# A change to a kernel

A Trainium2 kernel in Tile for eight cores. Each change is traced through the code before it is run; then its result is given, and at the end why.

## The inputs

From the reference program:

~~~python
kernel_name = 'mk_conv_seq_d2_conv_nchw256_7e3a4a'
~~~

The reference program's inputs, by name, type and shape, before any split over the cores:

~~~text
x: bfloat16 [2, 256, 64, 64]
L0_conv_mask: bfloat16 [2, 1, 32, 32]
L0_conv_Wq: bfloat16 [256, 256]
L0_conv_bq: bfloat16 [256]
L0_conv_Wk: bfloat16 [256, 256]
L0_conv_bk: bfloat16 [256]
L0_conv_Wv: bfloat16 [256, 256]
L0_conv_bv: bfloat16 [256]
L0_conv_Wf: bfloat16 [256, 512]
L0_conv_bf: bfloat16 [256]
L1_conv_qkv_w: bfloat16 [256, 768]
L1_conv_qkv_b: bfloat16 [768]
L1_conv_out_w: bfloat16 [256, 256]
L1_conv_out_b: bfloat16 [256]
L1_conv_ca_w1: bfloat16 [256, 64]
L1_conv_ca_b1: bfloat16 [64]
L1_conv_ca_w2: bfloat16 [64, 256]
L1_conv_ca_b2: bfloat16 [256]
L1_conv_sa_w1: bfloat16 [64, 4, 7, 7]
L1_conv_sa_b1: bfloat16 [64]
L1_conv_bn1_g: bfloat16 [64]
L1_conv_bn1_b: bfloat16 [64]
L1_conv_bn1_m: bfloat16 [64]
L1_conv_bn1_v: bfloat16 [64]
L1_conv_sa_w2: bfloat16 [256, 1, 7, 7]
L1_conv_sa_b2: bfloat16 [256]
L1_conv_bn2_g: bfloat16 [256]
L1_conv_bn2_b: bfloat16 [256]
L1_conv_bn2_m: bfloat16 [256]
L1_conv_bn2_v: bfloat16 [256]
~~~

## The kernel

This version passes the check below.

~~~python
import numpy as np
import concourse.bass as bass
from concourse import mybir
BF = mybir.dt.bfloat16
F32 = mybir.dt.float32
F16 = mybir.dt.float16
U16 = mybir.dt.uint16
ACTF = mybir.ActivationFunctionType
ALU = mybir.AluOpType
AX = mybir.AxisListType
EALL = ("core_a", "core_b", "hbm")
def input_shard_spec():
    spec = {"L1_conv_sa_w1": (EALL, None, None, None), "L1_conv_sa_w2": (EALL, None, None, None)}
    for n in ("sa_b1", "bn1_g", "bn1_b", "bn1_m", "bn1_v", "sa_b2", "bn2_g", "bn2_b", "bn2_m", "bn2_v"):
        spec["L1_conv_" + n] = (EALL,)
    return spec
EXP_A, EXP_H, EXP_K = 5.145103251417542e-06, 249.64432627785365, 0.6810701335507963
def _resize_matrix():
    r = np.zeros((64, 32), np.float32)
    for o in range(64):
        s = (o + 0.5) / 2 - 0.5
        i0 = int(np.floor(s))
        f = s - i0
        for i, w in ((i0, 1 - f), (i0 + 1, f)):
            r[o, min(max(i, 0), 31)] += w
    return r
def kernel(tc, ins, outs):
    nc = tc.nc
    out = outs[0]
    pe, act, dve, pool_e, sp = nc.tensor, nc.scalar, nc.vector, nc.gpsimd, nc.sync
    GROUPS = [list(range(8))]
    import ml_dtypes
    rT = np.ascontiguousarray(_resize_matrix().T)
    ident_d = nc.inline_tensor(np.eye(128, dtype=ml_dtypes.bfloat16), name="ident_c")
    rtb_d = nc.inline_tensor(rT.astype(ml_dtypes.bfloat16), name="rtb_c")
    jm_d = nc.inline_tensor(np.tile(np.repeat(np.eye(4, dtype=np.float32), 16, axis=0), (2, 1)), name="jm_c")
    nid_d = nc.inline_tensor((-np.eye(128)).astype(ml_dtypes.bfloat16), name="nid_c")
    def dap(h, offset, dims):
        return bass.AP(tensor=h, offset=offset, ap=[list(d) for d in dims])
    from contextlib import ExitStack
    with ExitStack() as es:
        cst = es.enter_context(tc.sbuf_pool(name="cst", bufs=1))
        wrk = es.enter_context(tc.sbuf_pool(name="wrk", bufs=1))
        ps = es.enter_context(tc.psum_pool(name="ps", bufs=1))
        drm = es.enter_context(tc.tile_pool(name="drm", bufs=1, space=bass.MemoryType.DRAM))
        def psS(dt=F32, shape=(128, 2, 512)):
            return ps.tile(list(shape), dt, name="S", tag="S", bufs=3)
        pid = nc.sync.partition_id()
        ident = cst.tile([128, 128], BF, name="ident")
        sp.dma_start(out=ident[:], in_=ident_d[:, :])
        wraw = {}
        def load_w(n, cols, eng):
            t = cst.tile([128, 2, cols], BF, name="raw_" + n)
            eng.dma_start(out=t[:], in_=ins["L0_conv_" + n][:, :].rearrange("(t p) c -> p t c", p=128))
            wraw[n] = t
        xo = {}
        def load_xo(b):
            t = cst.tile([128, 2, 512], BF, name=f"xo{b}")
            sp.dma_start(
                out=t[:],
                in_=ins["x"][b, :, bass.ds(pid * 8, 8), :].rearrange("(t p) h w -> p t (h w)", p=128),
            )
            xo[b] = t
        load_w("Wk", 256, act)
        load_xo(0)
        load_w("Wv", 256, act)
        load_w("Wq", 256, act)
        x00 = cst.tile([128, 2, 1024], BF, name="x00")
        sp.dma_start(out=x00[:], in_=ins["x"][0, :, 0:16, :].rearrange("(t p) h w -> p t (h w)", p=128))
        load_xo(1)
        def vec(n, eng=pool_e, cols=2, p=128, pre="L1_conv_"):
            t = cst.tile([p, cols], BF, name="v_" + n)
            eng.dma_start(out=t[:], in_=ins[pre + n][:].rearrange("(t p) -> p t", p=p), allow_slow_non_contiguous=True)
            return t
        bk = vec("bk", pre="L0_conv_")
        bq = vec("bq", pre="L0_conv_")
        L = {}
        def late_loads():
            L["bv"] = vec("bv", pre="L0_conv_")
            L["bfv"] = vec("bf", pre="L0_conv_")
            load_w("Wf", 512, pool_e)
            maskb = cst.tile([32, 2, 32], BF, name="maskb")
            pool_e.dma_start(out=maskb[:], in_=ins["L0_conv_mask"][:, 0, :, :].rearrange("b i j -> i b j"))
            rtb = cst.tile([32, 64], BF, name="rtb")
            pool_e.dma_start(out=rtb[:], in_=rtb_d[:, :])
            nident = cst.tile([128, 128], BF, name="nident")
            pool_e.dma_start(out=nident[:], in_=nid_d[:, :])
            rto = cst.tile([32, 8], BF, name="rto")
            sp.dma_start(out=rto[:], in_=rtb_d[:, bass.ds(pid * 8, 8)], allow_slow_non_contiguous=True)
            def load_kxn(n, cols, kt=2, p=128):
                t = cst.tile([p, kt, cols], BF, name="w_" + n)
                pool_e.dma_start(out=t[:], in_=ins["L1_conv_" + n][:, :].rearrange("(t p) c -> p t c", p=p))
                return t
            L.update(maskb=maskb, rtb=rtb, nident=nident, rto=rto)
            L["ca1"] = load_kxn("ca_w1", 64)
            L["ca2"] = load_kxn("ca_w2", 256, kt=1, p=64)
            L["wqkv"] = load_kxn("qkv_w", 768)
            L["wout"] = load_kxn("out_w", 256)
            L["cab1"] = vec("ca_b1", cols=1, p=64)
            L["cab2"] = vec("ca_b2")
            L["bqkv"] = vec("qkv_b", cols=6)
            L["bout"] = vec("out_b")
        wT = {}
        def tr_w(n, kt):
            p_ = psS(BF, (128, 2, 1024))
            t = cst.tile([128, kt, 256], BF, name="T_" + n)
            pv = p_[:].rearrange("p a b -> p (a b)")
            for kc in range(kt):
                for ot in range(2):
                    k = kc * 2 + ot
                    pe.transpose(pv[:, k * 128:(k + 1) * 128], wraw[n][:, ot, kc * 128:(kc + 1) * 128], ident[:])
            dve.tensor_copy(t[:].rearrange("p a b -> p (a b)"), pv[:, :kt * 256])
            wT[n] = t
        KT, VT, QT = {}, {}, {}
        QSC = float(256.0 / np.log(2.0) / np.sqrt(32.0))
        ESC = float(np.log(2.0) / 256.0)
        KG = {(b, ct): cst.tile([128, 8, 512], BF, name=f"KG{b}{ct}", tag=f"KG{b}{ct}", bufs=1) for b in range(2) for ct in range(2)}
        VG = {(b, ct): cst.tile([128, 8, 512], BF, name=f"VG{b}{ct}", tag=f"VG{b}{ct}", bufs=1) for b in range(2) for ct in range(2)}
        own = {}
        def load_k(ct, head=False):
            p_ = psS()
            t = cst.tile([128, 1024], BF, name=f"K0{ct}")
            for hf in range(2):
                for kc in range(2):
                    pe.matmul(p_[:, hf, :], lhsT=wT["Wk"][:, kc, ct * 128:(ct + 1) * 128],
                              rhs=x00[:, kc, hf * 512:(hf + 1) * 512], start=(kc == 0), stop=(kc == 1))
                if head:
                    act.activation(t[:, hf * 512:(hf + 1) * 512], p_[:, hf, :], ACTF.Identity, bias=bkf[:, ct:ct + 1])
            if not head:
                dve.tensor_scalar(t[:], p_[:].rearrange("p a b -> p (a b)"), bk[:, ct:ct + 1], None, op0=ALU.add)
            KT[ct] = t
        def own_k(b):
            p_ = psS()
            for ct in range(2):
                for kc in range(2):
                    pe.matmul(p_[:, ct, :], lhsT=wT["Wk"][:, kc, ct * 128:(ct + 1) * 128],
                              rhs=xo[b][:, kc, :], start=(kc == 0), stop=(kc == 1))
            for ct in range(2):
                t = cst.tile([128, 512], BF, name=f"ko{ct}", tag=f"ko{ct}", bufs=2)
                dve.tensor_scalar(t[:], p_[:, ct, :], bk[:, ct:ct + 1], None, op0=ALU.add)
                own["K", b, ct] = t
        def own_v(b):
            p_ = psS(F32, (128, 4, 256))
            for tt in range(4):
                for kc in range(2):
                    pe.matmul(p_[:, tt, :], lhsT=xo[b][:, kc, tt * 128:(tt + 1) * 128],
                              rhs=wT["Wv"][:, kc, :], start=(kc == 0), stop=(kc == 1))
            for ct in range(2):
                t = cst.tile([128, 4, 128], BF, name=f"vo{ct}", tag=f"vo{ct}", bufs=2)
                dve.tensor_copy(t[:], p_[:, :, ct * 128:(ct + 1) * 128])
                own["V", b, ct] = t
        def share(b):
            order = [(G, k, ct) for ct in range(2) for G, k in ((KG, "K"), (VG, "V"))]
            with tc.collective(replica_groups=GROUPS, shared_outs=[G[b, ct][:] for G, k, ct in order], sems=4) as cc:
                inc = []
                for i, (G, k, ct) in enumerate(order):
                    src = own[k, b, ct]
                    inc.append(cc.remote_dma_broadcast_einops(
                        G[b, ct][:], src[:] if k == "K" else src[:].rearrange("p a c -> p (a c)"),
                        remote_sem=cc.sems[i], repeat="R p f -> S p R f"))
                for i, (G, k, ct) in enumerate(order):
                    cc.wait_inc(cc.sems[i], inc[i], acquire=[G[b, ct][:]])
        def k_tile(b, ct, kt, h):
            r = slice(32 * h, 32 * h + 32)
            if b == 0 and kt < 8:
                return KT[ct][r, kt * 128:(kt + 1) * 128]
            return KG[b, ct][r, kt // 4, (kt % 4) * 128:(kt % 4 + 1) * 128]
        def v_tile(b, ct, kt, h):
            c = slice(h * 32, h * 32 + 32)
            if b == 0 and kt < 8:
                return VT[ct][:, kt, c]
            return VG[b, ct][:, kt // 4, (kt % 4) * 128 + h * 32:(kt % 4) * 128 + h * 32 + 32]
        def load_q(b):
            p_ = psS()
            for ct in range(2):
                for kc in range(2):
                    pe.matmul(p_[:, ct, :], lhsT=wT["Wq"][:, kc, ct * 128:(ct + 1) * 128],
                              rhs=xo[b][:, kc, :], start=(kc == 0), stop=(kc == 1))
            t = cst.tile([128, 2, 512], BF, name=f"Q{b}")
            for ct in range(2):
                dve.tensor_scalar(t[:, ct, :], p_[:, ct, :], bq[:, ct:ct + 1], QSC, op0=ALU.add, op1=ALU.mult)
            QT[b] = t
        def load_v(ct):
            p_ = psS(F32, (128, 8, 128))
            for tt in range(8):
                for kc in range(2):
                    pe.matmul(p_[:, tt, :], lhsT=x00[:, kc, tt * 128:(tt + 1) * 128],
                              rhs=wT["Wv"][:, kc, ct * 128:(ct + 1) * 128], start=(kc == 0), stop=(kc == 1))
            t = cst.tile([128, 8, 128], BF, name=f"V0{ct}")
            dve.tensor_copy(t[:], p_[:])
            VT[ct] = t
        ones = cst.tile([128, 32], BF, name="ones")
        dve.memset(ones[:], 1.0)
        Ss, Ps, OD, Fz = {}, {}, {}, {}
        def qk(b, ct, kt, warm):
            Ss[b, ct, kt] = [psS() for _ in range(2)]
            if warm:
                pe.matmul(Ss[b, ct, kt][0][:, 0, 0:256], lhsT=ident[:], rhs=xo[0][:, 0, 0:256], start=True, stop=True)
            for h in range(4):
                pe.matmul(Ss[b, ct, kt][h // 2][:, h % 2, :],
                          lhsT=k_tile(b, ct, kt, h),
                          rhs=QT[b][32 * h:32 * h + 32, ct, :], start=True, stop=True)
        clk = {"act": 0.0, "dve": 0.0}
        half_b = []
        ready = {}
        def dve_cost(t):
            clk["dve"] = max(clk["dve"], clk["act"]) + t
        def exp_b(u, y, f, P, part):
            fh = f[:].bitcast(F16)
            if part == 0:
                dve.tensor_tensor(fh, fh, fh, op=ALU.mult)
            elif part == 1:
                dve.tensor_scalar(fh, fh, EXP_K, None, op0=ALU.add)
            else:
                dve.tensor_tensor(P[:].rearrange("p a b -> p (a b)"), fh, P[:].rearrange("p a b -> p (a b)"), op=ALU.mult)
                ready[u] = clk["dve"] + 1.0
        def flush_b():
            if half_b:
                args = half_b.pop()
                for part in range(3):
                    exp_b(*args, part)
        def exp_dve(u, S, P):
            y = wrk.tile([128, 1024], U16, name="ey", tag="ey", bufs=2)
            f = wrk.tile([128, 1024], U16, name="ef", tag="ef", bufs=2)
            steps = [
                lambda: dve.tensor_scalar(y[:], S[:].rearrange("p a b -> p (a b)"), 32512.0, 0.0,
                                          op0=ALU.add, op1=ALU.max),
                lambda: dve.tensor_scalar(f[:], y[:], 0xFF, None, op0=ALU.bitwise_and),
                lambda: dve.tensor_scalar(P[:].bitcast(U16).rearrange("p a b -> p (a b)"), y[:], 1, 0x7F80,
                                          op0=ALU.logical_shift_right, op1=ALU.bitwise_and),
                lambda: dve.tensor_scalar(f[:].bitcast(F16), f[:], EXP_H, float(np.sqrt(EXP_A)),
                                          op0=ALU.add, op1=ALU.mult),
            ]
            dve_cost(3.9)
            for i, g in enumerate(steps):
                g()
            half_b.append((u, y, f, P))
            flush_b()
        def ex(b, ct, kt, on_dve):
            u = (b, ct, kt)
            Ps[u] = []
            ready[u] = clk["act"]
            for c in range(2):
                t = wrk.tile([128, 2, 512], BF, name="P", tag="P", bufs=12)
                Ps[u].append(t)
                if c == 1 and on_dve:
                    ready[u] = None
                    exp_dve(u, Ss[u][c], t)
                else:
                    act.activation(t[:], Ss[u][c][:], ACTF.Exp, scale=ESC)
                    clk["act"] += 0.904
            del Ss[u]
        navs = {}
        def av(b, ct, kt):
            i = navs.get((b, ct), 0)
            navs[b, ct] = i + 1
            if i == 0:
                OD[b, ct] = (ps.tile([128, 512], F32, name="O", tag="O", bufs=1),
                             ps.tile([128, 512], F32, name="D", tag="D", bufs=1))
            O, D = OD[b, ct]
            P = Ps.pop((b, ct, kt))
            for h in range(4):
                pe.matmul(O[32 * h:32 * h + 32, :],
                          lhsT=v_tile(b, ct, kt, h),
                          rhs=P[h // 2][:, h % 2, :], start=(i == 0), stop=(i == 31))
            for h in range(4):
                pe.matmul(D[32 * h:32 * h + 32, :], lhsT=ones[:], rhs=P[h // 2][:, h % 2, :],
                          start=(i == 0), stop=(i == 31))
            if i == 31:
                rec = wrk.tile([128, 512], F32, name="rec", tag="rec", bufs=1)
                f = cst.tile([128, 512], BF, name=f"F{b}{ct}")
                if (b, ct) == (1, 1):
                    dve.reciprocal(rec[:], D[:])
                    dve.tensor_tensor(f[:], O[:], rec[:], op=ALU.mult)
                else:
                    dc = wrk.tile([128, 512], F32, name="dc", tag="dc", bufs=1)
                    oc = wrk.tile([128, 512], F32, name="oc", tag="oc", bufs=1)
                    dve.tensor_copy(dc[:], D[:])
                    dve.tensor_copy(oc[:], O[:])
                    dve.reciprocal(rec[:], dc[:])
                    dve.tensor_tensor(f[:], oc[:], rec[:], op=ALU.mult)
                    dve_cost(5.5)
                Fz[b, ct] = f
        M = {}
        conv = {}
        def setup_bias():
            bff = cst.tile([128, 2], F32, name="bff")
            p_ = psS()
            for ot in range(2):
                for kc in range(2):
                    pe.matmul(p_[:, 0, ot:ot + 1], lhsT=wT["Wf"][:, 2 + kc, ot * 128:(ot + 1) * 128],
                              rhs=L["bv"][:, kc:kc + 1], start=(kc == 0), stop=(kc == 1))
            dve.tensor_tensor(bff[:], p_[:, 0, 0:2], L["bfv"][:], op=ALU.add)
            conv["bff"] = bff
            bo = cst.tile([128, 2], F32, name="bo2")
            p2 = psS()
            for ot in range(2):
                for kc in range(2):
                    pe.matmul(p2[:, 0, ot:ot + 1], lhsT=L["wout"][:, kc, ot * 128:(ot + 1) * 128],
                              rhs=L["bqkv"][:, 4 + kc:5 + kc], start=(kc == 0), stop=(kc == 1))
            dve.tensor_tensor(bo[:], p2[:, 0, 0:2], L["bout"][:], op=ALU.add)
            conv["bo"] = bo
            c2h = cst.tile([128, 2], F32, name="c2h")
            dve.tensor_scalar(c2h[:], L["cab2"][:], 0.5, None, op0=ALU.mult)
            conv["c2h"] = c2h
            c1f = cst.tile([64, 1], F32, name="c1f")
            dve.tensor_copy(c1f[:], L["cab1"][:])
            conv["c1f"] = c1f
            bqks = cst.tile([128, 6], F32, name="bqks")
            dve.tensor_scalar(bqks[:, 0:2], L["bqkv"][:, 0:2], 0.125, None, op0=ALU.mult)
            dve.tensor_copy(bqks[:, 2:6], L["bqkv"][:, 2:6])
            conv["bqks"] = bqks
        def setup_mask(b):
            p_ = psS()
            pe.matmul(p_[0:32, 0, 0:8], lhsT=L["maskb"][:, b, :], rhs=L["rto"][:], start=True, stop=True)
            t1 = wrk.tile([32, 8, 128], BF, name="t1", tag="oc", bufs=1)
            dve.tensor_copy(t1[:], p_[0:32, 0, 0:8].unsqueeze(2).broadcast_to([32, 8, 128]))
            p2 = psS()
            for r in range(8):
                pe.matmul(p2[:, 0, r * 64:(r + 1) * 64], lhsT=t1[:, r, :], rhs=L["rtb"][:], start=True, stop=True)
            m = cst.tile([128, 512], BF, name=f"m{b}")
            dve.tensor_copy(m[:], p2[:, 0, :])
            M[b] = m
        l1d = drm.tile([4, 8, 7, 128], BF, name="l1d")
        l2d = drm.tile([2, 4, 7, 128, 4], BF, name="l2d")
        def bvec(n, p):
            t = cst.tile([128, p], BF, name="b_" + n + str(p))
            pool_e.dma_start(out=t[:], in_=dap(ins["L1_conv_" + n], 0, [[0, 128], [1, p]]))
            return t
        cs = {}
        def inv0(v, p, cols, nm):
            tv = cst.tile([p, cols], F32, name="iv_" + nm)
            dve.tensor_scalar(tv[:], v, 1e-5, None, op0=ALU.add)
            hm = cst.tile([p, cols], F32, name="ih_" + nm)
            pool_e.memset(hm[:], -0.5)
            tp = cst.tile([p, cols], F32, name="ip_" + nm)
            pool_e.tensor_tensor(tp[:], tv[:], hm[:], op=ALU.pow)
            cs["inv", nm] = tp
        def setup_conv_0():
            raw1 = cst.tile([32, 7, 7], BF, name="raw1")
            pool_e.dma_start(out=raw1[:], in_=ins["L1_conv_sa_w1"][:, :, :, :].rearrange("i j y x -> (i j) y x"))
            raw2 = cst.tile([8, 4, 7, 7], BF, name="raw2")
            pool_e.dma_start(out=raw2[:], in_=ins["L1_conv_sa_w2"][:, 0, :, :].rearrange("(i j) y x -> i j y x", j=4))
            for n, d, shp in (("bn1_v", [[1, 8], [0, 4], [1, 1]], [32, 1]), ("bn2_v", [[4, 8], [1, 4]], [8, 4]),
                              ("bn1_g", [[1, 8], [0, 4], [1, 1]], [32, 1]), ("bn2_g", [[4, 8], [1, 4]], [8, 4])):
                t = cst.tile(shp, BF, name="s_" + n)
                pool_e.dma_start(out=t[:], in_=dap(ins["L1_conv_" + n], 0, d), allow_slow_non_contiguous=True)
                cs[n] = t
            cs["v1"] = {n: bvec(n, 8) for n in ("bn1_v", "bn1_g", "bn1_m", "bn1_b", "sa_b1")}
            cs["v2"] = {n: bvec(n, 32) for n in ("bn2_v", "bn2_g", "bn2_m", "bn2_b", "sa_b2")}
            jm = cst.tile([128, 4], F32, name="jm")
            pool_e.dma_start(out=jm[:], in_=jm_d[:, :])
            cs["jm"] = jm
            cs["raw"] = raw1, raw2
            for b in range(2):
                for t in range(2):
                    X = cst.tile([128, 8, 70], BF, name=f"X{b}{t}")
                    pool_e.memset(X[:], 0.0)
                    conv["X", b, t] = X
                Y = cst.tile([128, 4, 70], BF, name=f"Y{b}")
                pool_e.memset(Y[:], 0.0)
                conv["Y", b] = Y
        def setup_conv_1():
            raw1, raw2 = cs["raw"]
            l1 = cst.tile([32, 7, 128], BF, name="l1")
            l2 = cst.tile([8, 7, 128, 4], BF, name="l2", tag="KG00", bufs=1)
            pool_e.memset(l1[:], 0.0)
            pool_e.memset(l2[:], 0.0)
            cs["l"] = raw1, raw2, l1, l2
            inv0(cs["bn1_v"][:], 32, 1, "1")
            inv0(cs["bn2_v"][:], 8, 4, "2")
            inv0(cs["v1"]["bn1_v"][:], 128, 8, "b1")
            for n, v in cs["v2"].items():
                t = wrk.tile([128, 8, 4], F32, name="sel", tag="sel", bufs=2)
                dve.tensor_tensor(t[:], v[:].rearrange("p (i j) -> p i j", j=4),
                                  cs["jm"][:].unsqueeze(1).broadcast_to([128, 8, 4]), op=ALU.mult)
                t2 = cst.tile([128, 8], F32, name="sel_" + n)
                dve.tensor_reduce(t2[:], t[:], axis=AX.X, op=ALU.add)
                cs["v2"][n] = t2
            inv0(cs["v2"]["bn2_v"][:], 128, 8, "b2")
        def setup_conv_2():
            raw1, raw2, l1, l2 = cs["l"]
            sc = {}
            for nm, g in (("1", "bn1_g"), ("2", "bn2_g")):
                sc[nm] = cst.tile(list(cs[g].shape), F32, name="ii_" + nm)
                dve.tensor_tensor(sc[nm][:], cs["inv", nm][:], cs[g][:], op=ALU.mult)
            i2 = sc["2"]
            dve.tensor_scalar(l1[:, :, 60:67], raw1[:].rearrange("p y x -> p x y"), sc["1"][:, 0:1], None, op0=ALU.mult)
            for dy in range(7):
                dve.tensor_tensor(l2[:, :, 66 - dy, :], raw2[:, :, dy, :].rearrange("p j x -> p x j"),
                                  i2[:].unsqueeze(1).broadcast_to([8, 7, 4]), op=ALU.mult)
            for i in range(8):
                sp.dma_start(out=l1d[:, i, :, :], in_=l1[4 * i:4 * i + 4, :, :])
            for i in range(8):
                sp.dma_start(out=l2d[i % 2, i // 2], in_=l2[i:i + 1])
            def bias(k, cols):
                vd = cs[f"v{k}"]
                t = cst.tile([128, cols], F32, name=f"cb{k}")
                iv = cst.tile([128, cols], F32, name=f"ci{k}")
                dve.tensor_tensor(iv[:], cs["inv", f"b{k}"][:], vd[f"bn{k}_g"][:], op=ALU.mult)
                dve.tensor_tensor(t[:], vd[f"sa_b{k}"][:], vd[f"bn{k}_m"][:], op=ALU.subtract)
                dve.tensor_tensor(t[:], t[:], iv[:], op=ALU.mult)
                dve.tensor_tensor(t[:], t[:], vd[f"bn{k}_b"][:], op=ALU.add)
                b1 = cst.tile([128, 4], F32, name=f"cbs{k}")
                for par in range(2):
                    q_ = slice(par * 64, par * 64 + 64)
                    dve.tensor_scalar(b1[q_, :], t[q_, :].rearrange("p (i a) -> p a i", a=2)[:, par, :],
                                      1.0 if k == 1 else 0.5, None, op0=ALU.mult)
                return b1
            conv["b1"] = bias(1, 8)
            conv["b2h"] = bias(2, 8)
        def setup_conv_3():
            l1h, o1 = l1d[:].tensor, l1d[:].offset
            for t in range(2):
                T = cst.tile([128, 8, 7, 64], BF, name=f"T1{t}", tag=f"KG0{t}", bufs=1)
                for a in range(2):
                    sp.dma_start(
                        out=T[a * 64:a * 64 + 64].rearrange("p i x r -> p (i x) r"),
                        in_=dap(l1h, o1 + (t * 2 + a) * 8 * 7 * 128, [[1, 64], [128, 56], [1, 64]]))
                conv["T1", t] = T
            conv["T2"] = [cst.tile([128, 2, 7, 4, 64], BF, name=f"T2{i}", tag=f"VG0{i}", bufs=1) for i in range(2)]
        def setup_conv_4(ip):
            l2h, o2 = l2d[:].tensor, l2d[:].offset
            T = wrk.tile([128, 7, 256], BF, name="T2r", tag="T2r", bufs=1)
            for par in range(2):
                sp.dma_start(out=T[par * 64:par * 64 + 64, :, :],
                             in_=dap(l2h, o2 + (par * 4 + ip) * 3584, [[4, 64], [512, 7], [1, 256]]))
            for q in range(4):
                pool_e.tensor_copy(
                    conv["T2"][ip // 2][:, ip % 2, :, q, :].rearrange("p x (j rb) -> p x j rb", j=4),
                    T[:].rearrange("p x (rb q j) -> p x q j rb", q=4, j=4)[:, :, q, :, :])
        st = {}
        nF = [0]
        def halves(b, dt=F32, n=512):
            if b == 0:
                p_ = psS(dt, (128, 2, n))
                return [p_[:, 0, :], p_[:, 1, :]]
            r = []
            for _ in range(2):
                tag = ("S", "O", "S", "D", "S")[nF[0] % 5]
                nF[0] += 1
                r.append(ps.tile([128, n], dt, name=tag, tag=tag, bufs=3 if tag == "S" else 1)[:])
            return r
        def pair(b, nm, shape, dt=BF):
            return [wrk.tile(shape, dt, name=f"{nm}_{i}", tag=f"{nm}_{i}", bufs=1)[:] for i in range(2)]
        def t_fuse(b):
            p_ = halves(b)
            for ot in range(2):
                pe.matmul(p_[ot], lhsT=L["nident"][:], rhs=xo[b][:, ot, :], start=True, stop=False)
                for kc in range(2):
                    pe.matmul(p_[ot], lhsT=wT["Wf"][:, kc, ot * 128:(ot + 1) * 128], rhs=xo[b][:, kc, :],
                              start=False, stop=False)
            for ot in range(2):
                for kc in range(2):
                    pe.matmul(p_[ot], lhsT=wT["Wf"][:, 2 + kc, ot * 128:(ot + 1) * 128], rhs=Fz[b, kc][:],
                              start=False, stop=(kc == 1))
            d = pair(b, "d", [128, 512])
            y0 = pair(b, "y0", [128, 512])
            for ot in range(2):
                dve.scalar_tensor_tensor(d[ot], p_[ot], conv["bff"][:, ot:ot + 1], M[b][:], op0=ALU.add, op1=ALU.mult)
                dve.tensor_tensor(
                    y0[ot].rearrange("p (w r c) -> p r w c", w=8, r=8),
                    d[ot].rearrange("p (r w c) -> p r w c", r=8, w=8),
                    xo[b][:, ot, :].rearrange("p (r w c) -> p r w c", r=8, w=8), op=ALU.add)
            st["y0", b] = y0
        def t_ca1(b):
            p_ = halves(b)[0]
            for kc in range(2):
                pe.matmul(p_[0:64, :], lhsT=L["ca1"][:, kc, :], rhs=st["y0", b][kc], start=(kc == 0), stop=(kc == 1))
            h = wrk.tile([64, 512], BF, name="h", tag="h", bufs=1)
            if b == 1:
                act.activation(h[:], p_[0:64, :], ACTF.Relu, bias=conv["c1f"][:, 0:1])
            else:
                dve.tensor_scalar(h[:], p_[0:64, :], L["cab1"][:, 0:1], 0.0, op0=ALU.add, op1=ALU.max)
            st["h", b] = h
        def t_ca2(b):
            p_ = halves(b)
            for ot in range(2):
                pe.matmul(p_[ot], lhsT=L["ca2"][:, 0, ot * 128:(ot + 1) * 128], rhs=st["h", b][:], start=True, stop=True)
            a = pair(b, "d", [128, 512])
            x1 = pair(b, "x1", [128, 512])
            for ot in range(2):
                act.activation(a[ot], p_[ot], ACTF.Tanh, bias=conv["c2h"][:, ot:ot + 1], scale=0.5)
                dve.tensor_scalar(a[ot], a[ot], 0.5, 0.5, op0=ALU.mult, op1=ALU.add)
                dve.tensor_tensor(x1[ot], a[ot], st["y0", b][ot], op=ALU.mult)
            st["x1", b] = x1
        def t_qk(b, w):
            p_ = halves(b)
            for hp in range(2):
                for kc in range(2):
                    pe.matmul(p_[hp], lhsT=L["wqkv"][:, kc, (w * 2 + hp) * 128:(w * 2 + hp + 1) * 128],
                              rhs=st["x1", b][kc], start=(kc == 0), stop=(kc == 1))
            t = pair(b, f"qk{w}", [128, 512])
            for hp in range(2):
                c = w * 2 + hp
                sc = 0.125 if w == 0 else 1.0
                if b == 1 and hp == 1:
                    act.activation(t[hp], p_[hp], ACTF.Identity, bias=conv["bqks"][:, c:c + 1], scale=sc)
                else:
                    dve.tensor_scalar(t[hp], p_[hp], L["bqkv"][:, c:c + 1], sc, op0=ALU.add, op1=ALU.mult)
            st["qk", b, w] = t
        def t_v(b):
            p_ = halves(b)
            for wp in range(4):
                for kc in range(2):
                    pe.matmul(p_[wp // 2][:, (wp % 2) * 256:(wp % 2) * 256 + 256],
                              lhsT=st["x1", b][kc][:, wp * 128:(wp + 1) * 128],
                              rhs=L["wqkv"][:, kc, 512:768], start=(kc == 0), stop=(kc == 1))
            t = pair(b, "v1", [128, 512])
            for i in range(2):
                cp = act.copy if b == 1 else dve.tensor_copy
                cp(t[i], p_[i])
            st["v", b] = t
        def t_s(b):
            p_ = halves(b)
            q, k = st["qk", b, 0], st["qk", b, 1]
            for hp in range(2):
                for wp in range(4):
                    for w2 in range(2):
                        for h2 in range(2):
                            tok = slice((wp * 2 + w2) * 64, (wp * 2 + w2 + 1) * 64)
                            c = (hp * 4 + wp) * 64
                            pe.matmul(p_[h2][w2 * 64:w2 * 64 + 64, c:c + 64], lhsT=q[hp][h2 * 64:h2 * 64 + 64, tok],
                                      rhs=k[hp][h2 * 64:h2 * 64 + 64, tok], start=True, stop=True)
            mx = pair(b, "mx", [128, 8], F32)
            sx = pair(b, "sx", [128, 8, 64], F32)
            e = pair(b, "e", [128, 8, 64])
            sm = pair(b, "sm", [128, 8], F32)
            rc = pair(b, "rc", [128, 8], F32)
            pv = [p_[h].rearrange("p (g k) -> p g k", k=64) for h in range(2)]
            def sub(h):
                dve.tensor_reduce(mx[h], pv[h], axis=AX.X, op=ALU.max)
                dve.tensor_tensor(sx[h], pv[h], mx[h].unsqueeze(2).broadcast_to([128, 8, 64]), op=ALU.subtract)
                act.activation(e[h], sx[h], ACTF.Exp)
            def nrm(h):
                dve.tensor_reduce(sm[h], e[h], axis=AX.X, op=ALU.add)
                dve.reciprocal(rc[h], sm[h])
                eng = pool_e if (b == 1 and h == 0) else dve
                eng.tensor_tensor(e[h], e[h], rc[h].unsqueeze(2).broadcast_to([128, 8, 64]), op=ALU.mult)
            sub(0)
            sub(1)
            nrm(0)
            nrm(1)
            st["e", b] = e
        def t_tr(b):
            p_ = halves(b, BF, 1024)
            e = st["e", b]
            for g in range(16):
                for w2 in range(2):
                    s = slice(w2 * 64, w2 * 64 + 64)
                    pe.transpose(p_[w2][s, g * 64:(g + 1) * 64], e[g // 8][s, g % 8, :], ident[s, s])
            t = []
            for w2 in range(2):
                s = slice(w2 * 64, w2 * 64 + 64)
                pt = wrk.tile([128, 1024], BF, name=f"pt{w2}", tag=f"pt{w2}", bufs=1)
                cp = act.copy if (b == 1 and w2 == 1) else dve.tensor_copy
                cp(pt[s, :], p_[w2][s, :])
                t.append(pt)
            st["pt", b] = t
        def t_av(b):
            p_ = halves(b)
            pt, v = st["pt", b], st["v", b]
            for hp in range(2):
                for wp in range(4):
                    for h2 in range(2):
                        for w2 in range(2):
                            g = h2 * 8 + hp * 4 + wp
                            c = (hp * 4 + wp) * 64
                            s = slice(w2 * 64, w2 * 64 + 64)
                            h = hp * 2 + h2
                            vc = (wp % 2) * 256 + h * 64
                            pe.matmul(p_[w2][h2 * 64:h2 * 64 + 64, c:c + 64], lhsT=v[wp // 2][s, vc:vc + 64],
                                      rhs=pt[w2][s, g * 64:(g + 1) * 64], start=True, stop=True)
            t = wrk.tile([128, 8, 2, 64], BF, name="ob", tag="ob", bufs=1)
            for w2 in range(2):
                cp = act.copy if (b == 1 and w2 == 1) else dve.tensor_copy
                cp(t[:, :, w2, :], p_[w2].rearrange("p (g q) -> p g q", q=64))
            st["ob", b] = t
        recv = {b: [drm.tile([8, 2, 8, 512], BF, name=f"recv{b}{ct}") for ct in range(2)] for b in range(2)}
        def t_out(b):
            p_ = halves(b)
            ob = st["ob", b][:].rearrange("p (hp g) w q -> p hp (g w q)", hp=2)
            for ot in range(2):
                pe.matmul(p_[ot], lhsT=ident[:], rhs=st["x1", b][ot], start=True, stop=False)
                for kc in range(2):
                    pe.matmul(p_[ot], lhsT=L["wout"][:, kc, ot * 128:(ot + 1) * 128], rhs=ob[:, kc, :],
                              start=False, stop=(kc == 1))
            for ot in range(2):
                x2 = wrk.tile([128, 512], BF, name=f"x2{ot}", tag=f"x2{ot}", bufs=2)
                o_ = x2[:].rearrange("p (r w c) -> p w r c", r=8, w=8)
                i_ = p_[ot].rearrange("p (w r c) -> p w r c", w=8, r=8)
                if b == 1 and ot == 1:
                    act.activation(o_, i_, ACTF.Identity, bias=conv["bo"][:, ot:ot + 1])
                else:
                    dve.tensor_scalar(o_, i_, conv["bo"][:, ot:ot + 1], None, op0=ALU.add)
                st["x2", b, ot] = x2
        def t_xch(b):
            with tc.collective(replica_groups=GROUPS, shared_outs=[recv[b][0][:], recv[b][1][:]], sems=2) as cc:
                for ct in range(2):
                    inc = cc.remote_dma_broadcast_einops(
                        recv[b][ct][:], st["x2", b, ct][:], remote_sem=cc.sems[ct],
                        rearrange="R (a S i) f -> S i a R f", sizes=dict(a=2, i=8))
                    cc.wait_inc(cc.sems[ct], inc, acquire=[recv[b][ct][:]])
            qs = (sp, act) if b == 1 else (sp, sp)
            for ct in range(2):
                qs[ct].dma_start(
                    out=conv["X", b, ct][:, :, 3:67],
                    in_=recv[b][ct][:].rearrange("i a R (r w) -> (a R r) i w", r=8))
            X2 = wrk.tile([128, 4, 256], BF, name="X2", tag="X2", bufs=1)
            for ct in range(2):
                for par in range(2):
                    p0 = par * 64 + ct * 32
                    qs[ct].dma_start(
                        out=X2[p0:p0 + 32, :, :],
                        in_=recv[b][ct][:].rearrange("(ip par) a R (h e) -> par (a R h) ip e", par=2, e=256)[par])
            st["X2", b] = X2
        def t_conv1(b):
            p_ = psS()
            Y = conv["Y", b]
            def ev(ip):
                src, dst = p_[:, ip % 2, ip * 64:(ip + 1) * 64], Y[:, ip, 3:67]
                if b == 1 and ip % 2:
                    act.activation(dst, src, ACTF.Relu, bias=conv["b1"][:, ip:ip + 1])
                else:
                    dve.tensor_scalar(dst, src, conv["b1"][:, ip:ip + 1], 0.0, op0=ALU.add, op1=ALU.max)
            for ip in range(4):
                for t in range(2):
                    for dx in range(7):
                        for par in range(2):
                            i = ip * 2 + par
                            pe.matmul(p_[par * 64:par * 64 + 64, ip % 2, ip * 64:(ip + 1) * 64],
                                      lhsT=conv["T1", t][:, i, dx, :], rhs=conv["X", b, t][:, i, dx:dx + 64],
                                      start=(t == 0 and dx == 0), stop=(t == 1 and dx == 6))
                if ip:
                    ev(ip - 1)
            ev(3)
        every = {0: [drm.tile([128, 8, 256], BF, name=f"ev0{ip}") for ip in range(4)]}
        def t_conv2(b, ip):
            p_ = psS()
            Y = conv["Y", b]
            for q in range(4):
                for dx in range(7):
                    for par in range(2):
                        s = slice(par * 64, par * 64 + 64)
                        pe.matmul(p_[s, 0, q * 64:(q + 1) * 64], lhsT=conv["T2"][ip // 2][s, ip % 2, dx, q, :],
                                  rhs=Y[s, ip, dx:dx + 64], start=(dx == 0), stop=(dx == 6))
            z = wrk.tile([128, 256], BF, name=f"z{ip}", tag=f"z{ip}", bufs=1)
            act.activation(z[:], p_[:, 0, 0:256], ACTF.Tanh, bias=conv["b2h"][:, ip:ip + 1], scale=0.5)
            dve.tensor_scalar(z[:], z[:], 0.5, 0.5, op0=ALU.mult, op1=ALU.add)
            dve.tensor_tensor(z[:], z[:], st["X2", b][:, ip, :], op=ALU.mult)
            st["z", b, ip] = z
        def t_gather(b):
            if b == 1:
                every[1] = [cst.tile([128, 8, 256], BF, name=f"ev1{ip}", tag=f"KG1{ip // 2}" if ip % 2 else f"VG1{ip // 2}", bufs=1) for ip in range(4)]
            with tc.collective(replica_groups=GROUPS, shared_outs=[e_[:] for e_ in every[b]], sems=4) as cc:
                def fin(ip):
                    cc.wait_inc(cc.sems[ip], inc[ip], acquire=[every[b][ip][:]])
                    for par in range(2):
                        sp.dma_start(
                            out=out[b, :, :, :].rearrange("(R i j) (h y) w -> i (j h) R (y w)", i=8, j=4, y=4)[2 * ip + par],
                            in_=every[b][ip][par * 64:par * 64 + 64, :, :])
                inc = {}
                for ip in range(4):
                    if b == 1:
                        t_conv2(b, ip)
                    inc[ip] = cc.remote_dma_broadcast_einops(
                        every[b][ip][:], st["z", b, ip][:], remote_sem=cc.sems[ip], repeat="R p f -> S p R f")
                    if ip:
                        fin(ip - 1)
                fin(3)
        tail = [t_fuse, t_ca1, t_ca2, lambda b: t_qk(b, 0), lambda b: t_qk(b, 1), t_v, t_s, t_tr, t_av, t_out, t_xch,
                t_conv1] + [(lambda b, ip=ip: t_conv2(b, ip) if b == 0 else None) for ip in range(4)] + [t_gather]
        EN = mybir.EngineType
        with tc.manual_schedule(engines={EN.PE, EN.Activation, EN.DVE}):
            bkf = cst.tile([128, 2], F32, name="bkf")
            tr_w("Wk", 2)
            tr_w("Wv", 2)
            dve.tensor_copy(bkf[:], bk[:])
            own_k(0)
            tr_w("Wq", 2)
            own_v(0)
            share(0)
            load_k(0, head=True)
            load_q(0)
            late_loads()
            jobs = {}
            def put(n0, step, fs, cost, slot=True):
                for i, f in enumerate(fs):
                    n = n0 + i * step
                    while n in jobs:
                        n += 1
                    jobs[n] = f, cost, slot
            put(0, 1, [lambda: load_v(0)], 1.2)
            put(9, 3, [lambda: own_k(1), lambda: own_v(1)], 1.25)
            put(13, 1, [lambda: share(1)], 0.0, False)
            put(16, 3, [lambda: load_k(1), lambda: load_v(1), lambda: load_q(1)], 1.3)
            put(8, 1, [setup_conv_0], 0.0, False)
            put(37, 1, [setup_conv_1], 2.0, False)
            put(33, 1, [lambda: tr_w("Wf", 4)], 0.6)
            put(44, 1, [setup_conv_2], 2.5, False)
            put(67, 1, [setup_conv_3], 0.0, False)
            put(71, 3, [lambda ip=ip: setup_conv_4(ip) for ip in range(4)], 0.0, False)
            put(52, 4, [setup_bias, lambda: setup_mask(0), lambda: setup_mask(1)], 1.0)
            tcost = [2.1, 0.7, 1.2, 1.4, 1.4, 1.2, 5.5, 1.3, 1.3, 1.4, 0.0, 0.9, 0.5, 0.5, 0.5, 0.5, 0.0]
            units = [(b, ct, kt) for b in range(2) for ct in range(2) for kt in range(32)]
            LAG, DEPTH = 2, 5
            pend = []
            def flush(n, force):
                while pend:
                    m, u = next(((m, u) for m, u in pend if ready[u] is not None and ready[u] <= clk["act"]
                                 and m <= n - LAG), (None, None))
                    late = pend[0][0] <= n - DEPTH
                    if u is None or late:
                        m, u = pend[0]
                        if not (force or late):
                            return
                        if ready[u] is None:
                            flush_b()
                    pend.remove((m, u))
                    av(*u)
                    if not force:
                        return
            was = False
            for n, u in enumerate(units):
                tk = (n - 69) // 3 if n >= 69 and (n - 69) % 3 == 0 else len(tail)
                busy = tk < len(tail) or (n in jobs and jobs[n][2])
                on_dve = n >= 4 and u[2] < 29 and clk["dve"] - clk["act"] < 1.5 and not busy
                qk(*u, not was)
                was = on_dve
                if half_b and not on_dve and clk["dve"] <= clk["act"]:
                    flush_b()
                ex(*u, on_dve)
                pend.append((n, u))
                flush(n, u[2] == 31)
                if n in jobs:
                    f, c, _ = jobs.pop(n)
                    dve_cost(c)
                    f()
                if tk < len(tail):
                    dve_cost(tcost[tk])
                    tail[tk](0)
            assert not jobs and not pend and (127 - 69) // 3 + 1 >= len(tail)
            for f in tail:
                f(1)
~~~

## The check

Each version is built for the chip and then run in the instruction-level simulator with its race detector on. The run must end, and the outputs must be finite and agree with the reference within bounds. A version can fail by a data race, a semaphore race, a deadlock, NaN or inf, wrong values, a read of memory that it has not written, or a refusal by the build. The simulator fills memory that was never written with NaN and refuses most reads of bytes that still belong to an earlier tile. Tile gives a tile its slot at its first write; tiles of one tag take their slots in the order in which the code first writes them, while other ready work may be reordered; a deadlock over slots is found when the kernel is built. The race detector takes semaphore waits and drains, with what follows from them, as order. Queue order serves between TensorE's matmuls and transposes, except in the row-tile case below; on another engine it does not order a compute instruction's write after an earlier compute instruction's read, whatever the distance. It also counts as data races, when nothing orders them, two engines on one PSUM bank and 32-partition quadrant, reads included; two matmuls from different row tiles of one tiling mode into one bank and quadrant; and two Pool instructions in which different Q7 cores both read or both write the same 16 partitions, the cores being counted from each operand's start partition. A wait on an engine's compute instruction covers its earlier compute instructions. Most reads of SBUF or PSUM bytes last written under another tensor's name are refused, padding included.

## Change 1, to the kernel above

~~~diff
--- before.py
+++ after.py
@@ -4,6 +4,7 @@
 BF = mybir.dt.bfloat16
 F32 = mybir.dt.float32
 F16 = mybir.dt.float16
+I32 = mybir.dt.int32
 U16 = mybir.dt.uint16
 ACTF = mybir.ActivationFunctionType
 ALU = mybir.AluOpType
@@ -15,6 +16,7 @@
         spec["L1_conv_" + n] = (EALL,)
     return spec
 EXP_A, EXP_H, EXP_K = 5.145103251417542e-06, 249.64432627785365, 0.6810701335507963
+D_MIN, D_MAX = 1e-18, 1e18
 def _resize_matrix():
     r = np.zeros((64, 32), np.float32)
     for o in range(64):
@@ -34,6 +36,7 @@
     ident_d = nc.inline_tensor(np.eye(128, dtype=ml_dtypes.bfloat16), name="ident_c")
     rtb_d = nc.inline_tensor(rT.astype(ml_dtypes.bfloat16), name="rtb_c")
     jm_d = nc.inline_tensor(np.tile(np.repeat(np.eye(4, dtype=np.float32), 16, axis=0), (2, 1)), name="jm_c")
+    hm_d = nc.inline_tensor(np.repeat(np.eye(4, dtype=np.float32), 32, axis=0), name="hm_c")
     nid_d = nc.inline_tensor((-np.eye(128)).astype(ml_dtypes.bfloat16), name="nid_c")
     def dap(h, offset, dims):
         return bass.AP(tensor=h, offset=offset, ap=[list(d) for d in dims])
@@ -251,6 +254,73 @@
                     clk["act"] += 0.904
             del Ss[u]
         navs = {}
+        bads = {}
+        lim = cst.tile([128, 2], F32, name="lim")
+        pool_e.memset(lim[:, 0:1], -D_MAX)
+        pool_e.memset(lim[:, 1:2], D_MIN)
+        def softmax_guard(b):
+            c_ = ps.tile([1, 1], F32, name="S", tag="S", bufs=3) if b == 0 else ps.tile([1, 1], F32, name="O", tag="O", bufs=1)
+            for ct in range(2):
+                for i in range(2):
+                    pe.matmul(c_[:], lhsT=ones[:, 0:1], rhs=bads[b, ct][:, i:i + 1], start=(ct + i == 0), stop=(ct + i == 2))
+            ci = cst.tile([1, 1], I32, name=f"flag{b}")
+            (dve.tensor_copy if b == 0 else act.copy)(ci[:], c_[:])
+            rv = nc.values_load(ci[0:1, 0:1], min_val=0, max_val=4096)
+            with tc.If(rv > 0):
+                redo(b)
+        def redo(b):
+            hm = wrk.tile([128, 4], F32, name="hm", tag="hm", bufs=1)
+            sp.dma_start(out=hm[:], in_=hm_d[:, :])
+            o1 = wrk.tile([128, 128], BF, name="o1", tag="T2r", bufs=1)
+            dve.memset(o1[:], 1.0)
+            zz = wrk.tile([128, 512], BF, name="zz", tag="junk", bufs=1)
+            dve.memset(zz[:], 0.0)
+            for ct in range(2):
+                kf = KG[b, ct][:].rearrange("p r k -> p (r k)")
+                vf = VG[b, ct][:].rearrange("p r k -> p (r k)")
+                acc = wrk.tile([128, 512], F32, name="racc", tag="dc", bufs=1)
+                dve.memset(acc[:], 0.0)
+                with tc.For_i(0, 4, 1) as h:
+                    qm = wrk.tile([128, 512], BF, name="rqm", tag="ge", bufs=1)
+                    dve.tensor_tensor(qm[:], QT[b][:, ct, :], hm[:, bass.ds(h, 1)].broadcast_to([128, 512]), op=ALU.mult)
+                    neg = wrk.tile([1, 2, 512], BF, name="rneg", tag="ey", bufs=2)
+                    for qt in range(4):
+                        m = wrk.tile([128, 1], F32, name="rm", tag="rm", bufs=1)
+                        dve.memset(m[:], -3.0e38)
+                        with tc.For_i(0, 8, 1) as kc:
+                            sq = psS(F32, (128, 512))
+                            pe.matmul(sq[:], lhsT=qm[:, qt * 128:(qt + 1) * 128], rhs=kf[:, bass.ds(kc * 512, 512)],
+                                      start=True, stop=True)
+                            mt = wrk.tile([128, 1], F32, name="rmt", tag="rmt", bufs=1)
+                            dve.tensor_reduce(mt[:], sq[:], axis=AX.X, op=ALU.max)
+                            dve.tensor_tensor(m[:], m[:], mt[:], op=ALU.max)
+                        mh = wrk.tile([128, 2], BF, name="rmh", tag="rmh", bufs=1)
+                        dve.tensor_copy(mh[:, 0:1], m[:])
+                        dve.tensor_tensor(mh[:, 1:2], m[:], mh[:, 0:1], op=ALU.subtract)
+                        for i in range(2):
+                            r_ = psS(F32, (1, 128))
+                            pe.matmul(r_[:], lhsT=mh[:, i:i + 1], rhs=ident[:], start=True, stop=True)
+                            dve.tensor_scalar(neg[:, i, qt * 128:(qt + 1) * 128], r_[:], -1.0, None, op0=ALU.mult)
+                    od = psS()
+                    for i in range(2):
+                        pe.matmul(od[:, i, :], lhsT=o1[:], rhs=zz[:], start=True, stop=False)
+                    with tc.For_i(0, 32, 1) as kt:
+                        sT = psS(F32, (128, 512))
+                        pe.matmul(sT[:], lhsT=kf[:, bass.ds(kt * 128, 128)], rhs=qm[:], start=True, stop=False)
+                        for i in range(2):
+                            pe.matmul(sT[:], lhsT=o1[0:1, :], rhs=neg[0:1, i, :], start=False, stop=(i == 1))
+                        pp = wrk.tile([128, 512], BF, name="rp", tag="ef", bufs=2)
+                        act.activation(pp[:], sT[:], ACTF.Exp, scale=ESC)
+                        pe.matmul(od[:, 0, :], lhsT=vf[:, bass.ds(kt * 128, 128)], rhs=pp[:], start=False, stop=False)
+                        pe.matmul(od[:, 1, :], lhsT=o1[:], rhs=pp[:], start=False, stop=False)
+                    for i in range(2):
+                        pe.matmul(od[:, i, :], lhsT=o1[:], rhs=zz[:], start=False, stop=True)
+                    rr = wrk.tile([128, 512], F32, name="rr", tag="rec", bufs=1)
+                    dve.reciprocal(rr[:], od[:, 1, :])
+                    dve.tensor_tensor(rr[:], od[:, 0, :], rr[:], op=ALU.mult)
+                    dve.tensor_tensor(rr[:], rr[:], hm[:, bass.ds(h, 1)].broadcast_to([128, 512]), op=ALU.mult)
+                    dve.tensor_tensor(acc[:], acc[:], rr[:], op=ALU.add)
+                dve.tensor_copy(Fz[b, ct][:], acc[:])
         def av(b, ct, kt):
             i = navs.get((b, ct), 0)
             navs[b, ct] = i + 1
@@ -269,7 +339,11 @@
             if i == 31:
                 rec = wrk.tile([128, 512], F32, name="rec", tag="rec", bufs=1)
                 f = cst.tile([128, 512], BF, name=f"F{b}{ct}")
+                bad = cst.tile([128, 2], F32, name=f"bad{b}{ct}")
                 if (b, ct) == (1, 1):
+                    junk = wrk.tile([128, 512], BF, name="junk", tag="junk", bufs=1)
+                    act.activation(junk[:], D[:], ACTF.Relu, bias=lim[:, 0:1], accum_out=bad[:, 0:1])
+                    act.activation(junk[:], D[:], ACTF.Relu, bias=lim[:, 1:2], scale=-1.0, accum_out=bad[:, 1:2])
                     dve.reciprocal(rec[:], D[:])
                     dve.tensor_tensor(f[:], O[:], rec[:], op=ALU.mult)
                 else:
@@ -279,7 +353,14 @@
                     dve.tensor_copy(oc[:], O[:])
                     dve.reciprocal(rec[:], dc[:])
                     dve.tensor_tensor(f[:], oc[:], rec[:], op=ALU.mult)
-                    dve_cost(5.5)
+                    dve_cost(6.7)
+                    dve.tensor_reduce(bad[:, 0:1], dc[:], axis=AX.X, op=ALU.max)
+                    dve.tensor_reduce(bad[:, 1:2], dc[:], axis=AX.X, op=ALU.min)
+                    pool_e.tensor_scalar(bad[:, 0:1], bad[:, 0:1], D_MAX, None, op0=ALU.is_gt)
+                    pool_e.tensor_scalar(bad[:, 1:2], bad[:, 1:2], D_MIN, None, op0=ALU.is_lt)
+                b01 = cst.tile([128, 2], BF, name=f"b01{b}{ct}")
+                pool_e.tensor_scalar(b01[:], bad[:], 0.0, None, op0=ALU.is_gt)
+                bads[b, ct] = b01
                 Fz[b, ct] = f
         M = {}
         conv = {}
@@ -695,11 +776,11 @@
             put(13, 1, [lambda: share(1)], 0.0, False)
             put(16, 3, [lambda: load_k(1), lambda: load_v(1), lambda: load_q(1)], 1.3)
             put(8, 1, [setup_conv_0], 0.0, False)
-            put(37, 1, [setup_conv_1], 2.0, False)
+            put(68, 1, [setup_conv_1], 2.0, False)
             put(33, 1, [lambda: tr_w("Wf", 4)], 0.6)
-            put(44, 1, [setup_conv_2], 2.5, False)
-            put(67, 1, [setup_conv_3], 0.0, False)
-            put(71, 3, [lambda ip=ip: setup_conv_4(ip) for ip in range(4)], 0.0, False)
+            put(71, 1, [setup_conv_2], 2.5, False)
+            put(74, 1, [setup_conv_3], 0.0, False)
+            put(77, 3, [lambda ip=ip: setup_conv_4(ip) for ip in range(4)], 0.0, False)
             put(52, 4, [setup_bias, lambda: setup_mask(0), lambda: setup_mask(1)], 1.0)
             tcost = [2.1, 0.7, 1.2, 1.4, 1.4, 1.2, 5.5, 1.3, 1.3, 1.4, 0.0, 0.9, 0.5, 0.5, 0.5, 0.5, 0.0]
             units = [(b, ct, kt) for b in range(2) for ct in range(2) for kt in range(32)]
@@ -736,9 +817,12 @@
                     f, c, _ = jobs.pop(n)
                     dve_cost(c)
                     f()
+                if n == 67:
+                    softmax_guard(0)
                 if tk < len(tail):
                     dve_cost(tcost[tk])
                     tail[tk](0)
             assert not jobs and not pend and (127 - 69) // 3 + 1 >= len(tail)
+            softmax_guard(1)
             for f in tail:
                 f(1)
~~~

### Trace

1. Diff hunks in order.
 - `I32`, `D_MIN, D_MAX` and `hm_d` [128,4] F32: constants only.
 - `bads`, `lim` (two Pool memsets), `softmax_guard`, `redo`: PSUM tags S and O; SBUF tags hm, T2r, junk, dc, ge, ey, ef, rec, rm, rmt, rmh; `flag{b}`; a runtime If with nested loops.
 - `av` at `i == 31`: `bad`, `junk`, `b01`. ACT reads D for (1,1), DVE reductions run on `dc` otherwise, and Pool compares follow.
 - Jobs: `setup_conv_1` moves from 37 to 68, `setup_conv_2` from 44 to 71, `setup_conv_3` from 67 to 74, `setup_conv_4` from 71.. to 77...
 - Calls: `softmax_guard(0)` after n == 67, `softmax_guard(1)` before the last tail.

2. `lim`: is it written before use? `pool_e.memset(lim[:, 0:1], -D_MAX)` and `lim[:, 1:2]` cover both columns. The only readers are the two activations at unit 127. Both memsets start at partition 0, so each core stays on its own partitions.

3. `bad` for the first three (b, ct). `dve.tensor_reduce(bad[:, 0:1], dc[:], ... max)` and the min write both columns; Pool then replaces each column in place by a comparison with 1e18 or 1e-18, and `b01` compares with 0. D is a sum of 4096 exponentials, and the passing kernel already takes its reciprocal. Unless D leaves [1e-18, 1e18], both flags are 0. Pool touches SBUF only, and all three Pool operands start at partition 0, so each core reads what it wrote itself. The DVE-to-Pool edge is tracked on the tile.

4. (1,1): `act.activation(junk[:], D[:], ACTF.Relu, bias=lim[:, 0:1], accum_out=bad[:, 0:1])` gives Relu(D − 1e18) = 0 for every element, so the sum is 0. The second gives Relu(1e-18 − D) = 0. The ScalarE page of the Trainium skill puts relu in every set, so no wrong table is met, and the accumulator output sums fp32 along the free dim into an F32 column. `junk` is bf16, but nothing reads it.

5. Does ACT reading D race with DVE's `dve.reciprocal(rec[:], D[:])` on the same bank and quadrants? The Trainium skill's PSUM page does count read against read as a collision. Both are accesses to the one tile D, however, and Tile serialises any same-bank pair of two engines within a tensor. D's last matmul precedes both by a tracked dependency. No unordered pair is left.

6. `softmax_guard(0)`, by hand. `c_` is [1,1] F32 on tag S. Matmuls (ct,i) = (0,0), (0,1), (1,0), (1,1): start only at sum 0, stop only at sum 2. `start` at (0,0) clears the bits and the others add. lhsT is `ones[:, 0:1]` [128,1] and rhs is `b01` [128,1], both bf16. Are `bads[0,0]` and `bads[0,1]` set by n = 67? Unit n = 63 is (0,1,31), and `flush(n, u[2] == 31)` drains every pending entry, so both exist at 63.

7. Could taking an S slot deadlock? At n = 67 `ex` has already traced both reads of that unit's S tiles, and `flush_b` follows every `exp_dve` at once. So earlier S tiles have their last readers ahead of `c_` in program order. PE's matmul waits for those readers, DVE's copy waits for PE, and the loads of `ci` wait for DVE; no edge leads back. O and D are open for (1,0), since its `av` may have begun by n = 66; the b = 0 guard uses S and `redo(0)` uses only S, so that accumulation is not disturbed. For b = 1 the O tile is read by `tensor_tensor(f...)` before `c_` takes its slot.

8. `values_load`: sum 0 lies inside 0..4096 (the highest possible sum is 512). `ci` is fully written, one int32, by DVE or by ACT. With 0, the If body is skipped on this data.

9. The body must still build. Tags: `o1` on T2r comes before the first `setup_conv_4` (77) for b = 0 and after the last for b = 1. `zz` on junk: 1024 bytes both ways. `racc` on dc takes the slot after the `dc` tile's last read in the reductions; for ct = 1 it follows the ct = 0 `tensor_copy` into Fz. `neg` is 2048 bytes, as `ey` is. `pp` is 1024 bytes in the `ef` slot, `rr` 2048 in `rec`. PSUM: `od` holds one S slot through the kt loop while `sT` takes another of three; its `r_` and `sq` predecessors are read out first. No tile waits for one released after it.

10. Operands in the body. `sq` is [128,512] F32, one bank; `r_` is [1,128]; `sT` has K = 128 and then K = 1 matmuls into the same [128,512]. `tensor_tensor(rr[:], od[:, 0, :], rr[:])` has one PSUM input. Register offsets reach `kc*512 + 512` = 4096 at kc = 7 and `kt*128 + 128` = 4096 at kt = 31, inside the 8×512 row. Column h runs 0..3 of `hm`. All in range. How the builder treats If and loops inside `manual_schedule` is not in the printed lines.

11. Does `redo` lose K or V to the tag reuse? `l2` takes KG00 in `setup_conv_1`, now at 68, after the guard at 67. T1 (KG00, KG01) is at 74, T2 first written at 77 (VG00) and 83 (VG01). `ev1` takes KG1x and VG1x in `t_gather(1)`, after `softmax_guard(1)`. At the old job 37, `l2` would have taken KG00 too early for `redo`; the move closes that.

12. Do the moved jobs still finish before their readers? Order 68, 71, 74, 77, 80, 83, 86. `setup_conv_2` needs `cs["inv", ...]` from 68. Tail steps are at n = 69 + 3k; `t_conv1(0)` is k = 11, n = 102, and `t_conv2` starts at 105. `conv["b1"]`, T1 and T2 are all traced earlier. The jobs sit at residue 2 modulo 3 and the tail at residue 0, so no job is pushed by a collision. T1[0] on KG00 waits for the `l2` DMAs to DRAM, which are earlier.

13. The altered clocks change `on_dve` and the choice of pending unit. Is the P tag still safe with 12 slots? Whenever the oldest entry reaches n − 5 it is drained, so at most five units plus the current one hold 12 tiles. That bound does not depend on the clocks.

14. Space. The cst tiles of the old code add to about 126,200 bytes and the wrk tags to about 76,700, near 202,900 of about 212,800. New: junk 1024, ge 1024, and about fifteen tiles of 32 bytes, roughly 2,500. About 7,500 remain.

15. Weighing. No fault was found on the path run. The riskiest new access is ACT's read of D beside DVE's, closed by Tile's serialisation of same-bank accesses within one tile; next is `redo`'s use of KG00, closed by `put(68, 1, [setup_conv_1] ...)`. The remaining doubt is the builder's handling of the runtime branch with nested loops under the manual schedule. The forecast is that the guard reads 0, the branch is skipped and the outputs are unchanged.

Verdict before the run: it passes the check (chance of passing: 72 in 100).

### Result

The version passed the check.

## Why change 1 passed

A near version deadlocked:

~~~text
concourse.bass_interp.DeadlockException: Deadlock detected!
Tile l2_1176 (needed by I-1178, InstMemset from kernel.py::449) is waiting for a slot of tag 'KG00' of pool 'cst' (bufs=1); all of that tag's slots are held by KG00_125.
Tile S_1491 (needed by I-1493, InstMatmult from kernel.py::201) is waiting for a slot of tag 'S' (without tag= or offset=, a tile's tag is its name) of pool 'ps' (bufs=3); all of that tag's slots are held by S_1447, S_1473, S_1474.
Tile T11_1960 (needed by I-1961, InstDMACopy from kernel.py::498) is waiting for a slot of tag 'KG01' of pool 'cst' (bufs=1); all of that tag's slots are held by KG01_126.
[cut]
~~~

From that version to this one:

~~~diff
--- before.py
+++ after.py
@@ -777,9 +777,9 @@
             put(16, 3, [lambda: load_k(1), lambda: load_v(1), lambda: load_q(1)], 1.3)
             put(8, 1, [setup_conv_0], 0.0, False)
-            put(37, 1, [setup_conv_1], 2.0, False)
+            put(68, 1, [setup_conv_1], 2.0, False)
             put(33, 1, [lambda: tr_w("Wf", 4)], 0.6)
-            put(44, 1, [setup_conv_2], 2.5, False)
-            put(67, 1, [setup_conv_3], 0.0, False)
-            put(71, 3, [lambda ip=ip: setup_conv_4(ip) for ip in range(4)], 0.0, False)
+            put(71, 1, [setup_conv_2], 2.5, False)
+            put(74, 1, [setup_conv_3], 0.0, False)
+            put(77, 3, [lambda ip=ip: setup_conv_4(ip) for ip in range(4)], 0.0, False)
             put(52, 4, [setup_bias, lambda: setup_mask(0), lambda: setup_mask(1)], 1.0)
             tcost = [2.1, 0.7, 1.2, 1.4, 1.4, 1.2, 5.5, 1.3, 1.3, 1.4, 0.0, 0.9, 0.5, 0.5, 0.5, 0.5, 0.0]
~~~

The easiest place to break is `redo(0)`: `softmax_guard(0)` at n == 67 makes it read KG[0, 0], KG[0, 1], VG[0, 0] and VG[0, 1], and the setup jobs reuse those tags at bufs=1.

The code decides it. A slot is freed only after its tile's last access in code order, and those accesses now lie at n == 67. `put(68, 1, [setup_conv_1] ...)` and `put(74, 1, [setup_conv_3] ...)` place `l2` and the T1 tiles behind them. The T2 tiles get their slots only at their first write in `setup_conv_4`, now from 77 on; from 71 on in the near version they already stood behind the guard. The `ev1` tiles follow `softmax_guard(1)`.

In the near version l2 came at 37, so its memset waited for KG00_125, which redo would read only later; the message names that wait. T11 came at 67, and jobs run before the guard within one trip, so it waited for KG01_126. The S_1491 wait is likely a consequence: PE, ACT and DVE keep code order under `manual_schedule`, and DVE work needing `l2` stands ahead of redo and of the S readers. The message does not name that link.

In the original kernel 37 was safe: KG[0, 0] is last read at unit (0,0,31), n = 31, and KG[0, 1] at n = 63, before 67. The redo branch's numerical result on a taken path is not run, as far as the printed result shows.

On a chip. No chip run of this version is shown, and a pass in the simulator leaves that open.

The trace in hindsight. Step 11 decided it: it listed l2 on KG00, T1 on KG00 and KG01 and T2 on VG00 and VG01, and set 68, 74 and 77 against the guard at 67.

No step's conclusion proves false here, but two reasons are loose. Step 11 says that at 37 `l2` would have taken KG00 too early; the message shows `l2` waiting for that slot, so the old placing deadlocks and does not lose K. Step 12 rests the absence of collisions on the residues of jobs and tail, while `put` compares jobs only with other jobs; the job numbers are all distinct, so its conclusion stands. The space sum of step 14 recounts to 126,176 + 76,736 + 2,528 = 205,440 bytes, leaving about 7,400.

Step 10 left open how the builder treats the If and the nested loops under the manual schedule; the pass settles that they build. Steps 8 and 15 assumed that the flag reads 0 on the test's data; the pass does not show whether the branch was taken.

To carry over. When a change adds a late reader of a tile whose bufs=1 tag is reused, check that every later tenant's first write stands after that reader in code order, including the order of calls within one loop trip.
